# A change to a kernel

A Trainium2 kernel in Tile for eight cores. Each change is traced through the code before it is run; then its result is given, and at the end why.

## The inputs

From the reference program:

~~~python
kernel_name = 'mk_vit_tower_d2_tok_img512_r4_e273f9'
~~~

The reference program's inputs, by name, type and shape, before any split over the cores:

~~~text
x: bfloat16 [128, 2, 104, 104]
L0_tok_gamma: bfloat16 [10, 104, 104]
L0_tok_beta: bfloat16 [10, 104, 104]
L0_tok_W: bfloat16 [128, 10, 8, 8]
L0_tok_b: bfloat16 [128]
L0_attn_positions: bfloat16 [256, 128]
L0_attn_scales: bfloat16 [256]
L0_attn_values: bfloat16 [256, 128]
L0_attn_W_out: bfloat16 [128, 128]
L0_attn_b_out: bfloat16 [128]
L0_ffn_weight: bfloat16 [128, 128]
L1_ffn_router_w: bfloat16 [64, 128]
L1_ffn_bias: bfloat16 [64]
L1_ffn_shared_w_gate: bfloat16 [2, 64, 128]
L1_ffn_shared_w_up: bfloat16 [2, 64, 128]
L1_ffn_shared_w_down: bfloat16 [2, 128, 64]
L1_ffn_w_gate: bfloat16 [64, 64, 128]
L1_ffn_w_up: bfloat16 [64, 64, 128]
L1_ffn_w_down: bfloat16 [64, 128, 64]
~~~

## The kernel

This version passes the check below. Parts that the changes do not touch are left out, as marked.

~~~python
import numpy as np
import concourse.bass as bass
from concourse import mybir
FP = mybir.dt.float32
BF = mybir.dt.bfloat16
HF = mybir.dt.float16
FR = mybir.dt.float32r
AL = mybir.AluOpType
AF = mybir.ActivationFunctionType
AX = mybir.AxisListType
NB = 16
NP = 169
T = NB * NP
U = 338
NU = T // U
TT = 114
TO = (0, 112, 224)
E = 64
CAP = 4056.0
GRP = [list(range(8))]
# ... lines 21 to 24 left out
def kernel(tc, ins, outs):
    nc = tc.nc
    out = outs[0]
    V, S, G, PE, SY = nc.vector, nc.scalar, nc.gpsimd, nc.tensor, nc.sync
    outf = out[:, :, :].rearrange("b t d -> (b t) d")
    mask_np = np.zeros((80, 13, 104), np.float32)
    for s in range(5):
        for dy in range(8):
            m = np.ones((13, 104), np.float32)
# ... lines 34 to 41 left out
            for cc in range(2):
                mask_np[s * 16 + cc * 8 + dy] = m
    ind_np = np.zeros((128, 3, 16), np.float32)
    for p in range(128):
        b, q = p // 8, p % 4
        ind_np[p, 0, b] = 1
        ind_np[p, 1, b] = float(q == 0)
        ind_np[p, 2, b] = float(q == 3)
    utr_np = (np.arange(338)[None, :] >= np.arange(TT)[:, None]).astype(np.float32)
    tri_np = np.zeros((8, 64, 8), np.float32)
    for k in range(8):
        tri_np[k, :, :k] = 1
    vv = np.ones(128) / np.sqrt(128.0)
    cen = np.eye(128) - np.outer(vv, vv)
    w_ = vv.copy()
    w_[127] -= 1.0
    rot = (np.eye(128) - 2.0 * np.outer(w_, w_) / (w_ @ w_)) @ cen
    rot[127, :] = 0
    rot_d = nc.inline_tensor(np.ascontiguousarray(rot.T).astype(np.float32), name="rot_d")
    row_np = np.zeros((1, 512), np.float32)
# ... lines 62 to 65 left out
    ident_d = nc.inline_tensor(np.eye(128, dtype=np.float32), name="ident_d")
    mask_d = nc.inline_tensor(mask_np.reshape(80, 1352).astype(mybir.dt.np(BF)), name="mask_d")
    ind_d = nc.inline_tensor(ind_np.reshape(128, 48), name="ind_d")
    utr_d = nc.inline_tensor(utr_np.astype(mybir.dt.np(BF)), name="utr_d")
    tri_d = nc.inline_tensor(tri_np, name="tri_d")
    scr = nc.dram_tensor("scr", (8, LP), BF)
    gbs = nc.dram_tensor("gbs", (2, 8, 13520), BF)
    gates_d = nc.dram_tensor("gates_d", (E, T), BF)
    SC = float(1.0 / np.sqrt(512.0))
    x = ins["x"]
    with tc.sbuf_pool(name="cst", bufs=1) as C:
        man = {mybir.EngineType.PE, mybir.EngineType.Activation, mybir.EngineType.DVE, mybir.EngineType.Pool}
        pro = tc.manual_schedule()
        pro.__enter__()
        S.preload_act_table_set("natural_log_exp_and_others")
        zt = C.tile([8, GU], BF, name="zt")
        V.memset(zt[:], 0.0)
        SY.dma_start(out=scr[:, GU:LP - GU].rearrange("d (r x) -> d r x", x=104),
                     in_=x[:, :, :, :].rearrange("b c (py dy) x -> dy (b c py) x", dy=8))
        identf = C.tile([128, 128], FP, name="identf")
        identb = C.tile([128, 128], BF, name="identb")
        identh = C.tile([128, 128], HF, name="identh")
        cmat = C.tile([128, 128], FR, name="cmat")
        S.dma_start(out=scr[:, 0:GU], in_=zt[:])
        S.dma_start(out=scr[:, LP - GU:], in_=zt[:])
        for k, nm_ in enumerate(("L0_tok_gamma", "L0_tok_beta")):
            G.dma_start(out=gbs[k].rearrange("d (r x) -> d r x", x=104), in_=ins[nm_][:, :, :].rearrange("c (py dy) x -> dy (c py) x", dy=8))
        G.dma_start(out=identf[:], in_=ident_d[:, :])
        onesm = C.tile([128, 128], BF, name="onesm")
        V.memset(onesm[:], 1.0 / 128)
        onesf = C.tile([128, 128], FP, name="onesf")
# ... lines 97 to 106 stand in the diff
        V.memset(e7[:], 1e-7)
        VW = C.tile([128, 2, 128], HF, name="VW")
        VWc = C.tile([128, 2, 128], HF, name="VWc")
# ... lines 110 to 116 stand in the diff
        WD = C.tile([128, 33, 128], BF, name="WD")
        h = C.tile([128, T], FR, name="h")
        hf = h[:].bitcast(FP)
        x2 = C.tile([128, T], FP, name="x2")
        x4 = C.tile([128, T], HF, name="x4")
        triT = C.tile([64, 8], FP, name="triT")
# ... lines 123 to 130 stand in the diff
            return PS.tile([128, 512], FP, name=n, tag="b", bufs=4)
        def ppc(n):
            return PS.tile([128, 512], FP, name=n, tag="pc", bufs=3)
        def schedule(gens, order):
# ... lines 135 to 151 stand in the diff
            yield
            pv = PS.tile([128, 512], FP, name="pv", tag="v", bufs=1)
            rs_ = W.tile([128, U], FP, name="rs_")
            PE.matmul(pv[:, 0:n], onesm[:], sq[:, 0:n], start=True, stop=True)
# ... lines 156 to 162 stand in the diff
        wap = tc.sbuf_pool(name="wa", bufs=3)
        WA = wap.__enter__()
        cvp = tc.sbuf_pool(name="cv", bufs=1)
        P = cvp.__enter__()
        xs2 = NT.tile([128, 2, 26, 104], BF, name="xs2", tag="nat")
        SY.dma_start(out=xs2[:, 0], in_=x[:, :, :, :].rearrange("b c (q y) x -> (b c q) y x", q=4))
        wn = P.tile([128, 640], BF, name="wn")
        G.dma_start(out=wn[:], in_=ins["L0_tok_W"][:, :, :, :].rearrange("e c a b -> e (c a b)"))
        mk = P.tile([80, 1352], BF, name="mk")
        G.dma_start(out=mk[:], in_=mask_d[:, :])
        ind = P.tile([128, 3, 16], FP, name="ind")
        S.dma_start(out=ind[:], in_=ind_d[:, :].rearrange("p (a b) -> p a b", a=3))
        bcol = P.tile([128, 1], BF, name="bcol")
        G.dma_start(out=bcol[:], in_=ins["L0_tok_b"][:].rearrange("(p o) -> p o", o=1))
        cmr = P.tile([128, 128], FR, name="cmr")
        cmr32 = P.tile([128, 128], FP, name="cmr32")
        G.dma_start(out=cmr32[:], in_=rot_d[:, :])
        row = P.tile([1, 512], FP, name="row")
        G.dma_start(out=row[:], in_=row_d[:, :])
        gam = P.tile([80, 1352], BF, name="gam")
        bet = P.tile([80, 1352], BF, name="bet")
        for k, t_ in enumerate((gam, bet)):
            G.dma_start(out=t_[:], in_=bass.AP(tensor=gbs[:, :, :].tensor, offset=k * 108160, ap=[[1352, 10], [13520, 8], [1, 1352]]))
        xgb = [P.tile([128, 2, 1352], HF, name=f"xgb{i}") for i in range(4)]
        x1b = [P.tile([128, U], HF, name=f"x1b{i}") for i in range(3)]
        wT = P.tile([128, 8, 128], BF, name="wT")
        V.memset(wT[:], 0.0)
# ... lines 190 to 193 left out
        V.tensor_copy(identb[:], identf[:])
        V.tensor_copy(identh[:], identf[:])
        V.tensor_copy(cmr[:], cmr32[:])
        V.tensor_scalar(out=cmat[:], in0=identf[:], scalar1=-1.0 / 128, scalar2=None, op0=AL.add)
        wnv = wn[:].rearrange("e (k dx) -> e k dx", dx=8)
        pw = PS.tile([128, 1024], BF, name="pw", tag="b", bufs=4)
        for dx in range(8):
            PE.transpose(pw[0:80, dx * 128:dx * 128 + 128], wnv[:, :, dx], identb[:])
# ... lines 202 to 210 left out
        SY.dma_start(out=sc1[:], in_=ins["L0_attn_scales"][:].rearrange("(o d) -> o d", o=1).to_broadcast([128, 256]))
        xt = P.tile([80, NB, 1352], BF, name="xt")
        sv = scr[:, :]
        def load_xt(b0, nb):
            for s, (ysh, xsh) in enumerate(((0, 0), (4, -4), (4, 4), (-4, -4), (-4, 4))):
                for cc in range(2):
                    for dyd, nd in (((0, 8),) if s == 0 else ((0, 4), (4, 4))):
                        ysrc = dyd + ysh
                        base = GU + (ysrc // 8) * 104 + xsh + cc * 1352 + b0 * 2704
                        a = bass.AP(tensor=sv.tensor, offset=(ysrc % 8) * LP + base, ap=[[LP, nd], [2704, nb], [1, 1352]])
                        p0 = s * 16 + cc * 8 + dyd
# ... lines 222 to 225 left out
        SY.dma_start(out=triT[:], in_=tri_d[bass.ds(pid, 1), :, :].rearrange("o p f -> (o p) f"))
        SY.dma_start(out=utr[:], in_=utr_d[:, :])
# ... lines 228 to 232 left out
        SY.dma_start(out=rbb[:], in_=ins["L1_ffn_bias"][:].rearrange("(o d) -> o d", o=1).to_broadcast([128, 64]))
        st = P.tile([128, 2, 9], FP, name="st")
        xjunk = NT.tile([128, 26, 104], BF, name="xjunk", tag="nat")
        S.activation(xs2[:, 1], xs2[:, 0], AF.Square, accum_out=st[:, 1, 0:1])
        S.activation(xjunk[:], xs2[:, 0], AF.Copy, accum_out=st[:, 0, 0:1])
        S.copy(wT[0:80].rearrange("p a b -> p (a b)"), pw[0:80, :])
        pt = PS.tile([128, 1024], BF, name="ptw", tag="b", bufs=4)
        for a in range(2):
            PE.transpose(pt[:, a * 128:a * 128 + 128], pn[:, a, :], identb[:])
            PE.transpose(pt[:, 256 + a * 128:384 + a * 128], vn[:, a, :], identb[:])
        PE.transpose(pt[:, 512:640], won[:], identb[:])
        posT = P.tile([128, 256], HF, name="posT")
        onesq = P.tile([128, 256], HF, name="onesq")
        p32 = P.tile([128, 256], FP, name="p32")
        S.activation(p32[:], pt[:, 0:256], AF.Copy, scale=-2.0)
        vT_ = P.tile([128, 384], BF, name="vT_")
        S.copy(vT_[:], pt[:, 256:640])
        p2 = P.tile([128, 256], FP, name="p2")
        G.tensor_tensor(out=p2[:], in0=p32[:], in1=p32[:], op=AL.mult)
        pq = pmid("pq")
        PE.matmul(pq[:, 0:256], cmr32[:], p32[:], start=True, stop=False)
        pp = ppc("pp")
        PE.matmul(pp[0:1, 0:256], onesf[:, 0:1], p2[:], start=True, stop=True)
        prow = P.tile([1, 256], FP, name="prow")
        S.activation(prow[:], pp[0:1, 0:256], AF.Copy, scale=0.25)
        hi = P.tile([1, 256], HF, name="hi")
        S.copy(hi[:], prow[:])
        lo = P.tile([1, 256], FP, name="lo")
        G.tensor_tensor(out=lo[:], in0=prow[:], in1=hi[:], op=AL.subtract)
        PE.matmul(pq[:, 0:256], row[:, 0:128], prow[:], start=False, stop=True)
        def red(i, ysl, xsl):
            V.tensor_reduce(out=st[:, :, i:i + 1], in_=xs2[:, :, ysl, xsl], axis=AX.XY, op=AL.add)
        a4, z4, al = slice(0, 4), slice(100, 104), slice(0, 104)
        y0, y1, ya = slice(0, 4), slice(22, 26), slice(0, 26)
        mid = slice(4, 100)
# ... lines 268 to 279 left out
        V.tensor_tensor(out=st2[:, :, 0:1], in0=s_(1), in1=s_(2), op=AL.add)
        V.tensor_scalar(out=st2[:, :, 1:2], in0=s_(0), scalar1=5.0, scalar2=None, op0=AL.mult)
        V.scalar_tensor_tensor(out=st2[:, :, 0:1], in0=st2[:, :, 0:1], scalar=-2.0, in1=st2[:, :, 1:2], op0=AL.mult, op1=AL.add)
        V.tensor_tensor(out=s_(5), in0=s_(5), in1=s_(6), op=AL.add)
        V.scalar_tensor_tensor(out=st2[:, :, 1:2], in0=s_(3), scalar=-2.0, in1=s_(5), op0=AL.mult, op1=AL.subtract)
        V.tensor_tensor(out=s_(7), in0=s_(7), in1=s_(8), op=AL.add)
        V.scalar_tensor_tensor(out=st2[:, :, 2:3], in0=s_(4), scalar=-2.0, in1=s_(7), op0=AL.mult, op1=AL.subtract)
        for k in range(2):
            V.tensor_scalar(out=rs[:, k, :], in0=ind[:, 0, :], scalar1=st2[:, k, 0:1], scalar2=None, op0=AL.mult)
            V.scalar_tensor_tensor(out=rs[:, k, :], in0=ind[:, 1, :], scalar=st2[:, k, 1:2], in1=rs[:, k, :], op0=AL.mult, op1=AL.add)
            V.scalar_tensor_tensor(out=rs[:, k, :], in0=ind[:, 2, :], scalar=st2[:, k, 2:3], in1=rs[:, k, :], op0=AL.mult, op1=AL.add)
        gm = mk
        V.tensor_tensor(out=gm[:], in0=gam[:], in1=mk[:], op=AL.mult)
        pst = pmid("pst")
        PE.matmul(pst[:, 0:32], onesf[:], rs[:].rearrange("p a b -> p (a b)"), start=True, stop=True)
        mom = P.tile([128, 2, 16], FP, name="mom")
        V.tensor_scalar(out=mom[:].rearrange("p a b -> p (a b)"), in0=pst[:, 0:32], scalar1=1.0 / 108160, scalar2=None, op0=AL.mult)
        nm = P.tile([128, 16], FP, name="nm")
        rst = P.tile([128, 16], FP, name="rst")
        S.copy(posT[:], pq[:, 0:256])
        V.tensor_scalar(out=nm[:], in0=mom[:, 0, :], scalar1=-1.0, scalar2=None, op0=AL.mult)
        V.tensor_tensor(out=rst[:], in0=nm[:], in1=nm[:], op=AL.mult)
        V.tensor_tensor(out=rst[:], in0=mom[:, 1, :], in1=rst[:], op=AL.subtract)
        S.activation(rst[:], rst[:], AF.Ln, bias=e7[:])
        S.activation(rst[:], rst[:], AF.Exp, scale=-0.5)
# ... lines 305 to 308 left out
        pgb = pmid("pgb")
        for dx in range(8):
            PE.matmul(pgb[:, 0:169], wT[0:80, dx, :], gv[:, :, dx::8], start=dx == 0, stop=dx == 7)
        pgb2 = pmid("pgb2")
        for dx in range(8):
            PE.matmul(pgb2[:, 0:169], wT[0:80, dx, :], bv[:, :, dx::8], start=dx == 0, stop=dx == 7)
        def mul_image(b, e_, k=None):
            c = slice(0, 1352) if k is None else slice(k * 676, k * 676 + 676)
            e_.tensor_tensor(out=xgb[b // 2 % 4][0:80, b % 2, c], in0=xt[:, b, c], in1=gm[:, c], op=AL.mult)
        nmr = P.tile([128, 16], FP, name="nmr")
        V.tensor_tensor(out=nmr[:], in0=nm[:], in1=rst[:], op=AL.mult)
        for b, e_ in ((0, V), (1, V), (2, V), (3, G)):
# ... lines 321 to 324 left out
        V.tensor_scalar(out=Wb[:], in0=pgb2[:, 0:169], scalar1=bf32[:, 0:1], scalar2=None, op0=AL.add)
        pro.__exit__(None, None, None)
        def prep():
            yield
            pq2 = pmid("pq2")
# ... lines 330 to 332 left out
            S.copy(onesq[:], pq2[:, 0:256])
            for a in range(2):
                yield
                pv = pmid("pvw")
                PE.matmul(pv[:, 0:128], vT_[:, a * 128:a * 128 + 128], vT_[:, 256:384], start=True, stop=False)
                PE.matmul(pv[:, 0:128], onesm1[:], bo[:], start=False, stop=True)
                yield
                S.copy(VW[:, a, :], pv[:, 0:128])
                yield
                vmean = P.tile([128, 1], FP, name=f"vmean{a}")
                V.tensor_reduce(out=vmean[:], in_=VW[:, a, :], axis=AX.X, op=AL.add)
                V.tensor_scalar(out=vmean[:], in0=vmean[:], scalar1=-1.0 / 128, scalar2=None, op0=AL.mult)
                V.tensor_scalar(out=VWc[:, a, :], in0=VW[:, a, :], scalar1=vmean[:, 0:1], scalar2=None, op0=AL.add)
            yield
            S.copy(scl[:], sc1[:])
            S.copy(rb[:], rbb[:])
        def prep_ffn():
            yield
            wam = P.tile([128, 1], FP, name="wam")
            V.tensor_reduce(out=wam[:], in_=wf[:], axis=AX.X, op=AL.max, apply_absolute_value=True)
            yield
            pa = pmid("pa2")
            PE.transpose(pa[0:1, 0:128], wam[:], identf[:])
            yield
            am1 = P.tile([1, 1], FP, name="am1")
            V.tensor_reduce(out=am1[:], in_=pa[0:1, 0:128], axis=AX.X, op=AL.max)
            V.tensor_scalar(out=am1[:], in0=am1[:], scalar1=1e-12, scalar2=None, op0=AL.max)
            yield
            pb = pmid("pb2")
# ... lines 362 to 365 left out
            V.reciprocal(wsr[:, 1:2], wsr[:, 0:1])
# ... lines 367 to 372 left out
            pr = PS.tile([128, 1024], BF, name="pr", tag="b", bufs=4)
            PE.transpose(pr[:, 0:64], rwn[:], identb[0:64, 0:64])
            yield
            V.tensor_copy(rwT[:], pr[:, 0:64])
        offs = {}
        def pool_images():
            for u in range(NU):
# ... lines 380 to 383 left out
                for k in range(2):
                    b = u * 2 + k
                    G.tensor_scalar(out=off[:, k * 169:k * 169 + 169], in0=Wg[:], scalar1=nmr[:, b:b + 1], scalar2=1.0, op0=AL.mult, op1=AL.mult)
                G.tensor_tensor(out=off[:].rearrange("p (k n) -> p k n", k=2), in0=off[:].rearrange("p (k n) -> p k n", k=2), in1=Wb[:, None, :].to_broadcast([128, 2, 169]), op=AL.add)
                offs[u] = off
                if u >= 2 and u % 2 == 0:
                    for k in range(2):
                        yield
                        mul_image(2 * u + 1, G, k)
        def phase_a(u):
            sl = slice(u * U, (u + 1) * U)
# ... lines 395 to 400 left out
            pcv = pmid("pcv")
# ... lines 402 to 404 left out
            for k in range(2):
                b = u * 2 + k
                V.scalar_tensor_tensor(out=h[:, b * 169:b * 169 + 169], in0=pcv[:, k * 169:k * 169 + 169], scalar=rst[:, b:b + 1], in1=offs[u][:, k * 169:k * 169 + 169], op0=AL.mult, op1=AL.add)
            pc, rs_ = yield from layernorm(sl, U, cmr)
            yield
            x1 = x1b[u % 3]
            V.tensor_tensor(out=x1[0:127], in0=pc[0:127, 0:U], in1=rs_[0:127], op=AL.mult)
            yield
            x1q = WA.tile([128, U], HF, name="x1q")
            G.tensor_tensor(out=x1q[:], in0=x1[:], in1=x1[:], op=AL.mult)
            yield
            pds = [pmid("pd0"), pmid("pd1")]
            dd = WA.tile([TT, 768], FP, name="dd", bufs=4)
            for k in range(3):
                o = pds[k // 2][0:TT, (k % 2) * 256:(k % 2) * 256 + 256]
                PE.matmul(o, x1[:, TO[k]:TO[k] + TT], posT[:], start=True, stop=False)
                PE.matmul(o, x1q[:, TO[k]:TO[k] + TT], onesq[:], start=False, stop=True)
            yield
            V.tensor_scalar(out=dd[:, 0:512], in0=pds[0][0:TT, :], scalar1=1e-18, scalar2=None, op0=AL.max)
            V.tensor_scalar(out=dd[:, 512:768], in0=pds[1][0:TT, 0:256], scalar1=1e-18, scalar2=None, op0=AL.max)
# ... lines 425 to 427 left out
            S.activation(dd[:], dd[:], AF.Exp, scale=0.5)
            yield
            S.activation(dd[:], dd[:], AF.Ln, bias=c01[0:TT])
            yield
            S.activation(dd[:], dd[:], AF.Exp, scale=-1.0)
            yield
            mx = WA.tile([TT, 3], FP, name="mx")
            sm = WA.tile([TT, 3], FP, name="sm")
            for k in range(3):
                ks = slice(k * 256, k * 256 + 256)
                V.tensor_tensor_reduce(out=dd[:, ks], in0=dd[:, ks], in1=scl[0:TT], scale=1.0, scalar=-3.0e38, op0=AL.mult, op1=AL.max, accum_out=mx[:, k:k + 1])
# ... lines 439 to 441 left out
            ee = WA.tile([TT, 768], HF, name="ee")
            for k in range(3):
                ks = slice(k * 256, k * 256 + 256)
                S.activation(ee[:, ks], dd[:, ks], AF.Exp, bias=mx[:, k:k + 1], accum_out=sm[:, k:k + 1])
            yield
            V.reciprocal(sm[:], sm[:])
            yield
            for k in range(3):
                ks = slice(k * 256, k * 256 + 256)
                G.tensor_scalar(out=ee[:, ks], in0=ee[:, ks], scalar1=sm[:, k:k + 1], scalar2=1.0, op0=AL.mult, op1=AL.mult)
            yield
            aT = WA.tile([128, 2, U], HF, name="aT")
            pt = PS.tile([128, 2, 512], HF, name="pt2", tag="b", bufs=4)
            for k in range(3):
                for a in range(2):
                    PE.transpose(pt[:, a, TO[k]:TO[k] + TT], ee[:, k * 256 + a * 128:k * 256 + a * 128 + 128], identh[0:TT, 0:TT])
            yield
            pc = ppc("pc")
            PE.matmul(pc[:, 0:U], cmat[:], h[:, sl], start=True, stop=False)
            yield
            V.tensor_copy(aT[:], pt[:, :, 0:U])
            yield
            for a in range(2):
                PE.matmul(pc[:, 0:U], VWc[:, a, :], aT[:, a, :], start=False, stop=a == 1)
            po = pmid("po0")
            for a in range(2):
                PE.matmul(po[:, 0:U], VW[:, a, :], aT[:, a, :], start=a == 0, stop=a == 1)
            yield
            V.tensor_tensor(out=h[:, sl], in0=hf[:, sl], in1=po[:, 0:U], op=AL.add)
            rs_ = yield from variance(pc, U, True)
            yield
            V.tensor_tensor(out=x2[:, sl], in0=pc[:, 0:U], in1=rs_[:], op=AL.mult)
            yield
            V.tensor_reduce(out=am[:, u:u + 1], in_=x2[:, sl], axis=AX.X, op=AL.max, apply_absolute_value=True)
        wts = (("L1_ffn_w_gate", "L1_ffn_shared_w_gate", WG), ("L1_ffn_w_up", "L1_ffn_shared_w_up", WU), ("L1_ffn_w_down", "L1_ffn_shared_w_down", WD))
        nats = {}
        def load_weights(k):
            nm_, sh_, W_ = wts[k]
            nat = NT.tile([128, 33, 128], BF, name="nat", tag="nat")
            if W_ is WD:
# ... lines 482 to 487 left out
        def background():
            for k in range(3):
                W_ = wts[k][2]
                for j0 in range(0, 33, 8):
# ... lines 492 to 494 left out
                    pt = PS.tile([128, 1024], BF, name="pte", tag="b", bufs=4)
                    for j in range(n):
                        PE.transpose(pt[:, j * 128:j * 128 + 128], nat[:, j0 + j, :], identb[:])
                    ev = (k * 5 + j0 // 8) % 2
                    yield
                    if j0 == 32 and W_ is WD:
                        (V.tensor_scalar_mul if ev else S.mul)(W_[:, 32, :], pt[:, 0:128], 0.5)
                    else:
                        (V.tensor_copy if ev else S.copy)(W_[:, j0:j0 + n, :].rearrange("p a b -> p (a b)"), pt[:, 0:n * 128])
        load_weights(0)
        load_weights(1)
        with tc.manual_schedule(engines=man):
            schedule([phase_a(u) for u in range(2)] + [prep()] + [phase_a(u) for u in range(2, NU)] + [pool_images(), prep_ffn()],
# ... lines 508 to 511 left out
            V.tensor_reduce(out=ax1[:], in_=am[:], axis=AX.X, op=AL.max)
            ev = P.tile([128, 8, 1], FP, name="ev")
            with tc.collective(replica_groups=GRP, shared_outs=[ev[:]], sems=1) as cc:
                (recv,) = cc.sems
                cc.remote_dma_broadcast_einops(ev[:], ax1[:], remote_sem=recv, repeat="R p f -> S p R f")
                cc.wait_inc(recv, 16, acquire=[ev[:]])
            bg = background()
            for _ in range(12):
                next(bg)
            load_weights(2)
            for _ in range(2):
                next(bg)
            amc = P.tile([128, 1], FP, name="amc")
            V.tensor_reduce(out=amc[:], in_=ev[:].rearrange("p a b -> p (a b)"), axis=AX.X, op=AL.max)
            pa = pmid("pa3")
            PE.transpose(pa[0:1, 0:128], amc[:], identf[:])
            g1 = P.tile([1, 1], FP, name="g1")
            V.tensor_reduce(out=g1[:], in_=pa[0:1, 0:128], axis=AX.X, op=AL.max)
            V.tensor_scalar(out=g1[:], in0=g1[:], scalar1=1e-12, scalar2=None, op0=AL.max)
            pb = pmid("pb3")
            PE.matmul(pb[:, 0:1], onesf[0:1, :], g1[:], start=True, stop=True)
            V.tensor_copy(ga[:, 0:1], pb[:, 0:1])
            V.reciprocal(ga[:, 1:2], ga[:, 0:1])
            V.tensor_scalar(out=ga[:, 2:3], in0=ga[:, 1:2], scalar1=448.0, scalar2=None, op0=AL.mult)
            V.tensor_scalar(out=ga[:, 3:4], in0=ga[:, 0:1], scalar1=wcs[:, 0:1], scalar2=1.0 / 448.0, op0=AL.mult, op1=AL.mult)
        cvp.__exit__(None, None, None)
        wap.__exit__(None, None, None)
        rtp = tc.sbuf_pool(name="rt", bufs=1, reuse_waits="tile")
# ... lines 540 to 546 stand in the diff
            hs = h[:, sl]
            hsf = hf[:, sl]
            yield
            xs = WB.tile([128, U], FP, name="xs")
            V.tensor_scalar(out=xs[:], in0=x2[:, sl], scalar1=ga[:, 2:3], scalar2=None, op0=AL.mult)
            xq = WB.tile([128, U], BF, name="xq")
            q_ = e4m3(nc, WB, xq[:], xs, [128, U], "x")
            for d_ in (0.42, 0.42, 0.25):
                yield
                next(q_)
            yield
            po = pmid("pof")
# ... lines 559 to 708 stand in the diff
            chunks.append((c0, n))
            c0 += n
        def gates(c):
# ... lines 712 to 726 stand in the diff
            pos = {}
            todo = []
            def load_gates(c, q):
                c0, n = chunks[c]
                gb8 = P.tile([128, 4, 512], BF, name="gb", bufs=8)
                j = order[q]
                for e in range(2):
                    SY.dma_start(out=gb8[e * 64:e * 64 + 64, :, 0:n], in_=bass.AP(tensor=gd.tensor, offset=(2 * j + e) * T + c0, ap=[[0, 64], [2 * T, 4], [1, n]]))
                gbt[c, j // 4] = gb8
            def up(i):
# ... lines 737 to 744 stand in the diff
                S.activation(sg[:, 0:n], ph[:, 0:n], AF.Silu)
                if i % 4 == 1:
                    us = P.tile([128, 512], BF, name="us")
                    S.copy(us[:, 0:n], pu[:, 0:n])
                    st_[i] = (sg, us, n)
                else:
                    st_[i] = (sg, pu, n)
            def mul(i):
                sg, u_, n = st_[i]
                hu = P.tile([128, 512], BF, name="hu", bufs=LAG + 5)
                V.tensor_tensor(out=hu[:, 0:n], in0=sg[:, 0:n], in1=u_[:, 0:n], op=AL.mult)
                st_[i] = hu
            def gate(i):
                c, q = items[i]
                n = chunks[c][1]
                j = order[q]
# ... lines 761 to 774 stand in the diff
                    return
                m = n // 4
                fT = P.tile([128, 512], BF, name="fT", bufs=2)
                V.tensor_tensor(out=fT[:, 0:n], in0=hf[:, c0:c0 + n], in1=po[:, 0:n], op=AL.add)
# ... lines 779 to 788 stand in the diff
                        cc.remote_dma_broadcast_einops(ev[:], mine[:], remote_sem=recv, repeat="R p f -> S p R f")
                        cc.wait_inc(recv, 16, acquire=[ev[:]])
                def tail3():
                    ov = outf.rearrange("(r t) d -> r t d", r=8)[:, c0:c0 + n, :].rearrange("r (p k) d -> p r (k d)", k=4)
                    SY.dma_start(out=ov, in_=ev[:])
# ... lines 794 to 802 stand in the diff
                        load_gates(*loads[nl])
                        nl += 1
                    if i < NI:
                        up(i)
                    tgt = min(i - 2, NI - 1) if i >= NI else min(i - 2, int((i - LAG) * 1.2))
                    if 0 <= i - 1 < NI:
                        mul(i - 1)
                    k = 0
                    while gt <= tgt and (gt == 0 or k < 3):
# ... lines 812 to 826 stand in the diff
    for _ in e4m3(nc, P, dst, xs, shape, tag):
        pass
def e4m3(nc, P, dst, xs, shape, tag):
    V = nc.vector
    K = float(2 ** 20 + 1)
    Mg = float(1.5 * 2 ** 14)
    d = P.tile(shape, FP, name="qd" + tag)
    V.scalar_tensor_tensor(out=d[:], in0=xs[:], scalar=K, in1=xs[:], op0=AL.mult, op1=AL.subtract)
    yield
    V.scalar_tensor_tensor(out=d[:], in0=xs[:], scalar=K, in1=d[:], op0=AL.mult, op1=AL.subtract)
    yield
    V.tensor_scalar(out=dst, in0=d[:], scalar1=Mg, scalar2=Mg, op0=AL.add, op1=AL.subtract)
    yield
~~~

## The check

Each version is built for the chip and then run in the instruction-level simulator with its race detector on. The run must end, and the outputs must be finite and agree with the reference within bounds. A version can fail by a data race, a semaphore race, a deadlock, NaN or inf, wrong values, a read of memory that it has not written, or a refusal by the build. The simulator fills memory that was never written with NaN and refuses most reads of bytes that still belong to an earlier tile. Tile gives a tile its slot at its first write; tiles of one tag take their slots in the order in which the code first writes them, while other ready work may be reordered; a deadlock over slots is found when the kernel is built.

## Change 1, to the kernel above

~~~diff
--- before.py
+++ after.py
@@ -97,10 +97,10 @@
         V.memset(onesf[:], 1.0)
         onesm1 = C.tile([1, 128], BF, name="onesm1")
         V.memset(onesm1[:], 1.0)
-        zrow = C.tile([1, U], BF, name="zrow")
-        V.memset(zrow[:], 0.0)
         eps5 = C.tile([128, 1], FP, name="eps5")
         V.memset(eps5[:], 1e-5)
+        lsc = C.tile([128, 1], FP, name="lsc")
+        V.memset(lsc[:], float(0.5 * np.log(SC)))
         c01 = C.tile([128, 1], FP, name="c01")
         V.memset(c01[:], 0.1)
         e7 = C.tile([128, 1], FP, name="e7")
@@ -110,7 +110,7 @@
         scl = C.tile([128, 256], FP, name="scl")
         wq = C.tile([128, 128], BF, name="wq")
         wcs = C.tile([128, 1], FP, name="wcs")
-        rwT = C.tile([128, 64], FP, name="rwT")
+        rwT = C.tile([128, 64], BF, name="rwT")
         rb = C.tile([128, 64], FP, name="rb")
         WG = C.tile([128, 33, 128], BF, name="WG")
         WU = C.tile([128, 33, 128], BF, name="WU")
@@ -123,8 +123,6 @@
         am = C.tile([128, NU], FP, name="am")
         ga = C.tile([128, 4], FP, name="ga")
         utr = C.tile([TT, 338], BF, name="utr")
-        onesw = C.tile([TT, 338], BF, name="onesw")
-        V.memset(onesw[:], 1.0)
         psum = tc.psum_pool(name="ps", bufs=2)
         PS = psum.__enter__()
         def pmid(n):
@@ -135,17 +133,17 @@
             for g_ in gens:
                 next(g_)
             for d in order:
-                next(gens[int(d, 16)], None)
+                next(gens[int(d, 36)], None)
             assert all(next(g_, None) is None for g_ in gens)
         work = tc.sbuf_pool(name="wk", bufs=4)
         W = work.__enter__()
-        def layernorm(sl, n, cm):
+        def layernorm(sl, n, cm, bias=0.0):
             yield
             pc = ppc("pc")
             PE.matmul(pc[:, 0:n], cm[:], h[:, sl], start=True, stop=True)
-            rs_ = yield from variance(pc, n)
+            rs_ = yield from variance(pc, n, bias=bias)
             return pc, rs_
-        def variance(pc, n, par=False):
+        def variance(pc, n, par=False, bias=0.0):
             yield
             sq = W.tile([128, U], HF, name="sq")
             S.activation(sq[:, 0:n], pc[:, 0:n], AF.Square)
@@ -156,7 +154,7 @@
             yield
             S.activation(rs_[:, 0:n], pv[:, 0:n], AF.Ln, bias=eps5[:])
             yield
-            S.activation(rs_[:, 0:n], rs_[:, 0:n], AF.Exp, scale=-0.5)
+            S.activation(rs_[:, 0:n], rs_[:, 0:n], AF.Exp, scale=-0.5, bias=bias)
             return rs_
         natp = tc.sbuf_pool(name="nt", bufs=2, side="right")
         NT = natp.__enter__()
@@ -540,7 +538,7 @@
         R = rtp.__enter__()
         wbp = tc.sbuf_pool(name="wb", bufs=3, reuse_waits="tile")
         WB = wbp.__enter__()
-        vT = R.tile([64, T], FP, name="vT")
+        vT = R.tile([64, T], BF, name="vT")
         rk = R.tile([64, T], FP, name="rk")
         def phase_b(u):
             sl = slice(u * U, (u + 1) * U)
@@ -559,150 +557,149 @@
             PE.matmul(po[:, 0:U], wq[:], xq[:], start=True, stop=True)
             yield
             V.scalar_tensor_tensor(out=hs, in0=po[:, 0:U], scalar=ga[:, 3:4], in1=hsf, op0=AL.mult, op1=AL.add)
-            pc, rs_ = yield from layernorm(sl, U, cmat)
-            yield
-            x3 = WB.tile([128, U + 4], HF, name="x3")
+            pc, rs_ = yield from layernorm(sl, U, cmat, lsc[:])
+            yield
+            x3 = x3s[u]
             G.memset(x3[:, U:U + 4], 0.0)
             V.tensor_tensor(out=x3[:, 0:U], in0=pc[:, 0:U], in1=rs_[:], op=AL.mult)
             yield
-            en = WB.tile([86, 4, 170], HF, name="en", bufs=4)
-            xtk = WB.tile([86, 4, 128], HF, name="xtk", bufs=6)
-            pss = [pmid("ps0"), pmid("ps1")]
-            nm2 = WB.tile([86, 4], FP, name="nm2", bufs=4)
+            pc = ppc("pc")
             for b in range(2):
-                for k in range(2):
-                    o = b * 169 + k * 86
-                    PE.matmul(pss[b][0:86, k * 169:k * 169 + 169], x3[:, o:o + 86], x3[:, b * 169:b * 169 + 169], start=True, stop=True, skip_group_check=True)
-            ptk = PS.tile([128, 1024], HF, name="ptk", tag="b", bufs=4)
+                PE.matmul(pc[:, b * 169:b * 169 + 169], cmat[:], h[:, u * U + b * 169:u * U + b * 169 + 169], start=b == 0, stop=False, skip_group_check=True)
             for b in range(2):
-                for k in range(2):
-                    PE.transpose(ptk[0:86, (b * 2 + k) * 128:(b * 2 + k) * 128 + 128], x3[:, b * 169 + k * 86:b * 169 + k * 86 + 86], identh[:])
-            yield
-            for b in range(2):
-                V.tensor_reduce(out=nm2[:, b * 2:b * 2 + 2], in_=pss[b][0:86, 0:338].rearrange("p (k n) -> p k n", k=2), axis=AX.X, op=AL.max, negate=True)
-            yield
-            V.tensor_scalar(out=nm2[:], in0=nm2[:], scalar1=SC, scalar2=None, op0=AL.mult)
-            yield
-            rsum = WB.tile([86, 4], FP, name="rsum", bufs=4)
-            for b in range(2):
-                for k in range(2):
-                    i = b * 2 + k
-                    S.activation(en[:, i, 0:169], pss[b][0:86, k * 169:k * 169 + 169], AF.Exp, scale=SC, bias=nm2[:, i:i + 1], accum_out=rsum[:, i:i + 1])
-            yield
-            S.copy(xtk[:].rearrange("p a b -> p (a b)"), ptk[0:86, 0:512])
-            yield
-            V.reciprocal(rsum[:], rsum[:])
-            yield
-            for i in range(2):
-                G.tensor_scalar(out=en[:, i, 0:169], in0=en[:, i, 0:169], scalar1=rsum[:, i:i + 1], scalar2=1.0, op0=AL.mult, op1=AL.mult)
-            yield
-            for i in range(2, 4):
-                V.tensor_scalar(out=en[:, i, 0:169], in0=en[:, i, 0:169], scalar1=rsum[:, i:i + 1], scalar2=None, op0=AL.mult)
-            yield
-            et = WB.tile([86, 2, 340], HF, name="et")
-            pet = PS.tile([128, 2, 512], HF, name="pet", tag="b", bufs=4)
-            for b in range(2):
-                for k, nn in ((0, 86), (1, 83)):
-                    for r, mn in ((0, 86), (1, 83)):
-                        PE.transpose(pet[0:mn, r, b * 170 + k * 86:b * 170 + k * 86 + nn], en[0:nn, b * 2 + k, r * 86:r * 86 + mn], identh[0:nn, 0:nn])
-            yield
-            pc = ppc("pc")
-            PE.matmul(pc[:, 0:U], cmat[:], hs, start=True, stop=False)
-            yield
-            for r, mn in ((0, 86), (1, 83)):
-                S.copy(et[0:mn, r, :].rearrange("p (b n) -> p b n", b=2)[:, :, 0:169], pet[0:mn, r, 0:340].rearrange("p (b n) -> p b n", b=2)[:, :, 0:169])
-            yield
-            for dst, st0 in ((pc, False), (None, True)):
-                if dst is None:
-                    dst = po = pmid("po1")
-                for b in range(2):
-                    for r, mn in ((0, 86), (1, 83)):
-                        PE.matmul(dst[:, b * 169:b * 169 + 169], xtk[0:mn, b * 2 + r, :], et[0:mn, r, b * 170:b * 170 + 169], start=st0 and r == 0, stop=st0 and r == 1, skip_group_check=True)
-                if not st0:
-                    PE.matmul(pc[:, 0:U], onesm1[:], zrow[:], start=False, stop=True)
-            yield
-            V.tensor_tensor(out=hs, in0=hsf, in1=po[:, 0:U], op=AL.add)
-            rs_ = yield from variance(pc, U, True)
+                if b:
+                    yield
+                for r in range(2):
+                    PE.matmul(pc[:, b * 169:b * 169 + 169], xtks[u][:, b, r, :], ets[u][:, b, r, 0:169], start=False, stop=r == 1, skip_group_check=True)
+            rs_ = yield from variance(pc, U)
             yield
             x4f = WB.tile([128, U], FP, name="x4f")
             V.tensor_tensor(out=x4f[:], in0=pc[:, 0:U], in1=rs_[:], op=AL.mult)
+            yield
+            G.tensor_copy(x4[:, sl], x4f[:])
+            yield
+            xlo = WB.tile([128, U], HF, name="xlo")
+            G.tensor_tensor(out=xlo[:], in0=x4f[:], in1=x4[:, sl], op=AL.subtract)
             yield
             pl = pmid("pl")
             lgt = WB.tile([TT, 3, 64], FP, name="lgt")
             for k in range(3):
-                PE.matmul(pl[0:TT, k * 64:k * 64 + 64], x4f[:, TO[k]:TO[k] + TT], rwT[:], start=True, stop=True)
-            yield
-            G.tensor_copy(x4[:, sl], x4f[:])
-            yield
-            m8 = WB.tile([TT, 3, 8], FP, name="m8", bufs=4)
+                PE.matmul(pl[0:TT, k * 64:k * 64 + 64], x4[:, u * U + TO[k]:u * U + TO[k] + TT], rwT[:], start=True, stop=False)
+                PE.matmul(pl[0:TT, k * 64:k * 64 + 64], xlo[:, TO[k]:TO[k] + TT], rwT[:], start=False, stop=True)
+            yield
+            m8 = WB.tile([TT, 3, 8], FP, name="m8", bufs=8)
             V.tensor_tensor(out=lgt[:], in0=pl[0:TT, 0:192].rearrange("p (a b) -> p a b", a=3), in1=rb[0:TT, None, :].to_broadcast([TT, 3, 64]), op=AL.add)
             yield
             for k in range(3):
                 V.max(m8[:, k, :], lgt[:, k, :])
-            msk = WB.tile([TT, 3, 64], BF, name="msk", bufs=5)
-            eg = WB.tile([TT, 3, 64], FP, name="eg", bufs=4)
-            nmx = WB.tile([TT, 3], FP, name="nmx", bufs=4)
-            zz = WB.tile([TT, 3], FP, name="zz", bufs=4)
-            s6 = WB.tile([TT, 3], FP, name="s6", bufs=4)
-            e6 = WB.tile([TT, 3, 6], FP, name="e6", bufs=4)
-            yield
-            V.tensor_scalar(out=nmx[:].rearrange("p (a b) -> p a b", b=1), in0=m8[:, :, 0:1], scalar1=-1.0, scalar2=None, op0=AL.mult)
-            V.tensor_tensor(out=e6[:], in0=m8[:, :, 0:6], in1=m8[:, :, 0:1].to_broadcast([TT, 3, 6]), op=AL.subtract)
-            yield
-            S.activation(e6[:], e6[:], AF.Exp)
-            for k in range(3):
-                S.activation(eg[:, k], lgt[:, k], AF.Exp, bias=nmx[:, k:k + 1], accum_out=zz[:, k:k + 1])
+            msk = WB.tile([TT, 3, 64], BF, name="msk", bufs=8)
+            eg = WB.tile([TT, 6, 64], FP, name="eg", bufs=8)
+            gn = WB.tile([TT, 3, 64], BF, name="gn", bufs=8)
+            s6 = WB.tile([TT, 6], FP, name="s6", bufs=8)
+            yield
+            G.tensor_tensor(out=eg[:, 3:6], in0=lgt[:], in1=m8[:, :, 0:1].to_broadcast([TT, 3, 64]), op=AL.subtract)
             yield
             V.tensor_tensor(out=msk[:], in0=lgt[:], in1=m8[:, :, 5:6].to_broadcast([TT, 3, 64]), op=AL.is_ge)
             yield
-            V.tensor_reduce(out=s6[:], in_=e6[:], axis=AX.X, op=AL.add)
-            yield
-            V.scalar_tensor_tensor(out=s6[:], in0=zz[:], scalar=1e-9, in1=s6[:], op0=AL.mult, op1=AL.add)
-            yield
-            V.reciprocal(s6[:], s6[:])
-            yield
-            for k in range(3):
-                V.scalar_tensor_tensor(out=eg[:, k], in0=eg[:, k], scalar=s6[:, k:k + 1], in1=msk[:, k], op0=AL.mult, op1=AL.mult)
-            mc, mc2 = mcs[u], mcs[u + 1]
-            yield
-            G.tensor_tensor(out=mc2[:], in0=mc[:], in1=msk[:, 2], op=AL.add)
-            for k in range(2):
-                G.tensor_tensor(out=mc2[0:112, :], in0=mc2[0:112, :], in1=msk[0:112, k], op=AL.add)
-            yield
-            pt = pmid("plT")
-            for k in range(3):
-                PE.transpose(pt[0:64, TO[k]:TO[k] + TT], eg[:, k], identf[0:TT, 0:TT])
-            yield
-            S.copy(vT[:, sl], pt[0:64, 0:U])
-            yield
             prk = pmid("prk")
-            PE.matmul(prk[0:64, 0:U], mc[:], onesw[:, 0:U], start=True, stop=False)
-            PE.matmul(prk[0:64, 0:U], msk[0:112, 0], utr[0:112, 0:U], start=False, stop=False)
+            PE.matmul(prk[0:64, 0:U], msk[0:112, 0], utr[0:112, 0:U], start=True, stop=False)
             PE.matmul(prk[0:64, 112:U], msk[0:112, 1], utr[0:112, 0:U - 112], start=False, stop=False)
             PE.matmul(prk[0:64, 224:U], msk[:, 2], utr[:, 0:U - 224], start=False, stop=True)
             yield
-            S.copy(rk[:, sl], prk[0:64, 0:U])
-        mcs = [WB.tile([TT, 64], BF, name=f"mc{u}", bufs=1) for u in range(NU + 1)]
-        V.memset(mcs[0][:], 0.0)
+            S.activation(eg[:, 0:3], eg[:, 3:6], AF.Exp)
+            nexp.append(u)
+            if len(nexp) == NU:
+                S.preload_act_table_set("silu_and_others")
+            yield
+            G.tensor_tensor(out=eg[:, 3:6], in0=eg[:, 0:3], in1=msk[:], op=AL.mult)
+            yield
+            if u:
+                S.activation(rk[:, sl], prk[0:64, 0:U], AF.Identity, bias=rk[:, u * U - 1:u * U])
+            else:
+                S.copy(rk[:, sl], prk[0:64, 0:U])
+            yield
+            V.tensor_reduce(out=s6[:], in_=eg[:], axis=AX.X, op=AL.add)
+            yield
+            V.scalar_tensor_tensor(out=s6[:, 3:6], in0=s6[:, 0:3], scalar=1e-9, in1=s6[:, 3:6], op0=AL.mult, op1=AL.add)
+            yield
+            V.reciprocal(s6[:, 3:6], s6[:, 3:6])
+            yield
+            G.tensor_tensor(out=gn[:], in0=eg[:, 3:6], in1=s6[:, 3:6].rearrange("p (a b) -> p a b", b=1).to_broadcast([TT, 3, 64]), op=AL.mult)
+            yield
+            pt = PS.tile([128, 1024], BF, name="plT", tag="b", bufs=4)
+            for k in range(3):
+                PE.transpose(pt[0:64, TO[k]:TO[k] + TT], gn[:, k], identb[0:TT, 0:TT])
+            yield
+            S.copy(vT[:, sl], pt[0:64, 0:U])
+        nexp = []
+        x3s = [WB.tile([128, U + 4], HF, name="x3", bufs=NU) for u in range(NU)]
+        ens = [WB.tile([86, 2, 2, 172], HF, name="en", bufs=NU) for u in range(NU)]
+        xtks = [WB.tile([86, 2, 2, 128], HF, name="xtk", bufs=NU) for u in range(NU)]
+        ets = [WB.tile([86, 2, 2, 170], HF, name="et", bufs=NU) for u in range(NU)]
+        def image(u, b):
+            x3, en, xtk, et = x3s[u], ens[u][:, b], xtks[u][:, b], ets[u][:, b]
+            yield
+            pss = pmid("ps0")
+            for k in range(2):
+                o = b * 169 + k * 86
+                PE.matmul(pss[0:86, k * 169:k * 169 + 169], x3[:, o:o + 86], x3[:, b * 169:b * 169 + 169], start=True, stop=True, skip_group_check=True)
+            yield
+            nm2 = WB.tile([86, 2], FP, name="nm2", bufs=16)
+            V.tensor_reduce(out=nm2[:], in_=pss[0:86, 0:338].rearrange("p (k n) -> p k n", k=2), axis=AX.X, op=AL.max, negate=True)
+            yield
+            rsum = WB.tile([86, 2], FP, name="rsum", bufs=16)
+            for k in range(2):
+                S.activation(en[:, k, 0:169], pss[0:86, k * 169:k * 169 + 169], AF.Exp, bias=nm2[:, k:k + 1], accum_out=rsum[:, k:k + 1])
+            yield
+            V.reciprocal(rsum[:], rsum[:])
+            yield
+            G.memset(en[:, :, 169:172], 0.0)
+            for k in range(2):
+                G.tensor_scalar(out=en[:, k, 0:169], in0=en[:, k, 0:169], scalar1=rsum[:, k:k + 1], scalar2=1.0, op0=AL.mult, op1=AL.mult)
+            yield
+            ptk = PS.tile([128, 1024], HF, name="ptk", tag="b", bufs=4)
+            for k in range(2):
+                PE.transpose(ptk[0:86, k * 128:k * 128 + 128], x3[:, b * 169 + k * 86:b * 169 + k * 86 + 86], identh[:])
+            yield
+            pet = PS.tile([128, 1024], HF, name="pet", tag="b", bufs=4)
+            for k, nn in ((0, 86), (1, 83)):
+                for r in range(2):
+                    PE.transpose(pet[0:86, r * 512 + k * 86:r * 512 + k * 86 + nn], en[0:nn, k, r * 86:r * 86 + 86], identh[0:nn, 0:nn])
+            yield
+            S.activation(xtk.rearrange("p a b -> p (a b)"), ptk[0:86, 0:256], AF.Copy, scale=float(SC ** -0.5))
+            yield
+            S.copy(et[:, :, 0:169], pet[0:86, :].rearrange("p (r n) -> p r n", r=2)[:, :, 0:169])
+            if b:
+                yield
+                po = pmid("po1")
+                for b_ in range(2):
+                    for r in range(2):
+                        PE.matmul(po[:, b_ * 169:b_ * 169 + 169], xtks[u][:, b_, r, :], ets[u][:, b_, r, 0:169], start=r == 0, stop=r == 1, skip_group_check=True)
+                yield
+                sl = slice(u * U, (u + 1) * U)
+                V.tensor_tensor(out=h[:, sl], in0=hf[:, sl], in1=po[:, 0:U], op=AL.add)
         with tc.manual_schedule(engines=man):
-            schedule([phase_b(u) for u in range(NU)] + [bg],
-                ('0001010101021021020132103221102310243130224033204554002413054013430141506466315713015821464725522547'
-                 '7228352250333501033611630024300462246146117687414665414852151527700235503387051870615002163276233763'
-                 '2104130460642206564321103524533724121274477351311727654705746653882262828054483684730483548076178586'
-                 '716554333724355671622475641624744356567463537657765355744674567677665577675776667777'))
+            schedule([phase_b(u) for u in range(NU)] + [image(u, b) for u in range(NU) for b in range(2)] + [bg],
+                ('01o0102001231213402032405011034051214251o215230826938249385697886o739894o369735783891a9b28ac9bdac4db'
+                 '5a6ac3be6bde0fccefaadfdbe0afbebdafbcddccfd9c4ff75497fo4oeeeo0e5454gohg6h05go5hijgig1j6gih1hojhigigjb'
+                 'j1hhbgiiijihjjjo06o6o0610671k0l7ok012lk7d1lk2dkkl32l7lf7k1f32kll17kmnlm43nhm4hn0mmm0n2nn4m0m321nn00n'
+                 '2oo51mjj232534523406134l21406l3576n524n7506732563567153767260450331176450576411435364422634452211755'
+                 '0326761424367607550213407713664577246617725362574375773454675676'))
         cnt = R.tile([128, 1], FP, name="cnt")
-        V.memset(cnt[:], 0.0)
-        V.tensor_copy(cnt[0:64, :], rk[:, T - 1:T])
         ev2 = R.tile([128, 8, 1], FP, name="ev2")
-        with tc.collective(replica_groups=GRP, shared_outs=[ev2[:]], sems=1) as cc:
-            (recv,) = cc.sems
-            cc.remote_dma_broadcast_einops(ev2[:], cnt[:], remote_sem=recv, repeat="R p f -> S p R f")
-            cc.wait_inc(recv, 16, acquire=[ev2[:]])
         pre = R.tile([64, 8], FP, name="pre")
         thr = R.tile([64, 1], FP, name="thr")
-        V.tensor_tensor(out=pre[:], in0=ev2[0:64].rearrange("p a b -> p (a b)"), in1=triT[:], op=AL.mult)
-        V.tensor_reduce(out=thr[:], in_=pre[:], axis=AX.X, op=AL.add)
-        V.tensor_scalar(out=thr[:], in0=thr[:], scalar1=-1.0, scalar2=CAP, op0=AL.mult, op1=AL.add)
+        def counts():
+            V.memset(cnt[:], 0.0)
+            V.tensor_copy(cnt[0:64, :], rk[:, T - 1:T])
+            with tc.collective(replica_groups=GRP, shared_outs=[ev2[:]], sems=1) as cc:
+                (recv,) = cc.sems
+                cc.remote_dma_broadcast_einops(ev2[:], cnt[:], remote_sem=recv, repeat="R p f -> S p R f")
+                cc.wait_inc(recv, 16, acquire=[ev2[:]])
+        def thresholds():
+            V.tensor_tensor(out=pre[:], in0=ev2[0:64].rearrange("p a b -> p (a b)"), in1=triT[:], op=AL.mult)
+            V.tensor_reduce(out=thr[:], in_=pre[:], axis=AX.X, op=AL.add)
+            V.tensor_scalar(out=thr[:], in0=thr[:], scalar1=-1.0, scalar2=CAP, op0=AL.mult, op1=AL.add)
         gT = R.tile([64, T], BF, name="gT")
         chunks, c0 = [], 0
         for n in (400, 512, 512, 512, 512, 256):
@@ -712,15 +709,14 @@
             c0, n = chunks[c]
             V.scalar_tensor_tensor(out=gT[:, c0:c0 + n], in0=rk[:, c0:c0 + n], scalar=thr[:, 0:1], in1=vT[:, c0:c0 + n], op0=AL.is_le, op1=AL.mult)
             SY.dma_start(out=gates_d[:, c0:c0 + n], in_=gT[:, c0:c0 + n])
-        gates(0)
         wbp.__exit__(None, None, None)
         natp.__exit__(None, None, None)
-        psum.__exit__(None, None, None)
         order = [32] + list(range(32))
         items = [(c, q) for c in range(len(chunks)) for q in range(33)]
         NI = len(items)
-        LAG = 12
-        with tc.sbuf_pool(name="ew", bufs=4, reuse_waits="tile") as P, tc.psum_pool(name="ep", bufs=2, reuse_waits="tile") as PS:
+        LAG = 20
+        FIRST = 5
+        with tc.sbuf_pool(name="ew", bufs=4, reuse_waits="tile") as P:
             gd = gates_d[:, :]
             st_ = {}
             gbt = {}
@@ -737,8 +733,8 @@
                 c, q = items[i]
                 c0, n = chunks[c]
                 j = order[q]
-                ph = PS.tile([128, 512], FP, name="ph", bufs=3)
-                pu = PS.tile([128, 512], FP, name="pu", bufs=3)
+                ph = ppc("ph")
+                pu = pmid("pu")
                 PE.matmul(ph[:, 0:n], WG[:, j, :], x4[:, c0:c0 + n], start=True, stop=True)
                 PE.matmul(pu[:, 0:n], WU[:, j, :], x4[:, c0:c0 + n], start=True, stop=True)
                 sg = P.tile([128, 512], BF, name="sg")
@@ -761,14 +757,14 @@
                 hu = st_[i]
                 if j < 32:
                     gb = gbt[c, j // 4][:, j % 4, :]
-                    hg = P.tile([128, 512], BF, name="hg", bufs=6)
+                    hg = P.tile([128, 512], BF, name="hg", bufs=8)
                     (G if i % 2 else V).tensor_tensor(out=hg[:, 0:n], in0=hu[:, 0:n], in1=gb[:, 0:n], op=AL.mult)
                     st_[i] = hg
             def down(i, slot):
                 c, q = items[i]
                 c0, n = chunks[c]
                 if q == 0:
-                    pos[c] = PS.tile([128, 512], FP, name="po", bufs=1)
+                    pos[c] = PS.tile([128, 512], FP, name="po", tag="v", bufs=1)
                 po = pos[c]
                 PE.matmul(po[:, 0:n], WD[:, order[q], :], st_[i][:, 0:n], start=q == 0, stop=q == 32)
                 if q < 32:
@@ -779,10 +775,10 @@
                 mine = P.tile([m, 512], BF, name=f"mine{m}", bufs=2)
                 ev = P.tile([m, 8, 512], BF, name=f"evo{m}", bufs=3 if m == 128 else 1)
                 def tail1():
-                    pt = PS.tile([128, 512], BF, name="pt", bufs=1)
+                    pt = PS.tile([128, 1024], BF, name="pt", tag="b", bufs=4)
                     for k in range(4):
                         PE.transpose(pt[0:m, k * 128:k * 128 + 128], fT[:, k:n:4], identb[:])
-                    S.copy(mine[:], pt[0:m, :])
+                    S.copy(mine[:], pt[0:m, 0:512])
                 def tail2():
                     with tc.collective(replica_groups=GRP, shared_outs=[ev[:]], sems=1) as cc:
                         (recv,) = cc.sems
@@ -794,9 +790,13 @@
                 todo.extend([(slot + 2, tail1), (slot + 4, tail2), (slot + 14, tail3)])
             with tc.manual_schedule():
                 loads = [(c, q) for c in range(len(chunks)) for q in range(1, 33, 4)]
-                nl, gt, dn, nc_ = 0, 0, 0, 1
+                nl, gt, dn, nc_ = 0, 0, 0, 0
+                counts()
+                hold = 0
                 for i in range(NI + LAG + 30):
-                    while nc_ < len(chunks) and i >= 33 * nc_ - 28:
+                    if i == FIRST:
+                        thresholds()
+                    while nc_ < len(chunks) and i >= max(33 * nc_ - 22, FIRST):
                         gates(nc_)
                         nc_ += 1
                     while nl < len(loads) and loads[nl][0] * 33 + loads[nl][1] <= i + 18 and loads[nl][0] < nc_:
@@ -812,15 +812,18 @@
                         gate(gt)
                         gt += 1
                         k += 1
-                    while dn < gt - 2 or (i >= NI and dn < gt):
+                    while (dn < gt - 3 or (i >= NI and dn < gt)) and i >= hold:
                         down(dn, i)
                         dn += 1
+                        if dn % 33 == 0:
+                            hold = i + 2
                     for e in [e for e in todo if e[0] <= i]:
                         e[1]()
                         todo.remove(e)
                 assert dn == NI and not todo
         rtp.__exit__(None, None, None)
         work.__exit__(None, None, None)
+        psum.__exit__(None, None, None)
 def quant(nc, P, dst, src, sc, shape, tag):
     xs = P.tile(shape, FP, name="qx" + tag)
     nc.vector.tensor_scalar(out=xs[:], in0=src, scalar1=sc, scalar2=448.0, op0=AL.mult, op1=AL.min)
~~~

### Trace

**1. Hunks, in order.**
- `zrow` goes, `lsc` ([128,1] FP) comes, and `rwT` becomes BF. `onesw` goes.
- `schedule` reads base 36. `layernorm` and `variance` take a bias into the Exp.
- `vT` becomes BF.
- `phase_b` loses its attention part to `image(u, b)`. `x3s`, `ens`, `xtks` and `ets` hold NU = 8 slots each. The logits use `x4` plus `xlo`. The gate arithmetic is repacked into `eg` [TT,6,64], and the carry `mcs` becomes a bias on `rk`.
- The order string is new. The count exchange moves into `counts()` and `thresholds()`.
- The expert loop uses tags "pc", "b" and "v" of pool `ps`, which now closes after `work`. LAG is 20, `hg` has 8 slots, and `hold` is new.

**2. Scaling.** Exp(-0.5·ln v + 0.5·ln SC) is rstd·√SC, so `x3` carries √SC and the products carry SC. `nm2` needs no second factor. `xtk` is divided back by `scale=float(SC ** -0.5)`. Default `bias=0.0` is an immediate. This agrees with the old arithmetic.

**3. Is the accumulation in `pc` sound?** The b=0 matmul has start=True and clears the bank's bits. The b=1 matmul has start=False on columns 169–337, whose bits are clear, so it overwrites, as the Trainium skill states under PSUM. The four attention matmuls then find bits set and add. The b=1 columns receive no second start.

**4. Never-written bytes in `image`.** For r=1 the transpose reads `en` columns 86:172, and `G.memset(en[:, :, 169:172], 0.0)` covers the last three. For k=1 only rows 0:83 are read. `x3` columns reach 1·169+172 = 341 of 342, and the pad 338:342 is memset. Each `pet` half gets columns 0–85 and 86–168 on 86 partitions, and the copy takes 0:169. The odd count of 83 zeroes the following half-word, column 169, which nobody reads. `et` rows 83–85 for r=1 are zero against finite `xtk` rows.

**5. Segments and the order string.** After the first `next`, `phase_b` has 36 segments: 12 writes `x3`, 13 runs the `cmat` matmuls and attention b=0, 14 does b=1, 27 `prk`, 30 `rk`, 36 `vT`. `image` has 9 for b=0 and 11 for b=1 (9 copies `et`, 11 adds into `h`). That makes 8·36 + 8·9 + 8·11 = 448 tokens. The string has 464 characters, leaving 16 for `o`. The yield lines of `background` are partly left out; 15 groups of two minus the 14 already taken give 16. The closing `assert` would pass anyway, since each yield gives None.

**6. Does any image read `x3` or feed `ets` in the wrong order?** Counting by hand:
- `0` reaches 12 immediately before the first `8`; `1` reaches 12 immediately before `a`.
- `2` reaches 12 before `c`, `3` before `e`.
- `8` reaches 9 before `0` reaches 13, and `9` reaches 9 before 0:14. `9` reaches 11 only later, so `pc` takes the old `h`.
- Middle: 3:13 precedes f:11. Although 3:14 follows it, 3:14 does not read `h`.
- Last: m:9 and n:9 precede 7:13, which precedes n:11.

The required order holds at each of these.

**7. PSUM slots in that order.** Tag "b" has 4. At the dense place, `pet9`, `ps a`, `ps b`, `ps c` are live, 9:9 frees one, then d:1 takes it, and a:3 frees again. Tag "pc" has 3: at 0:13 the live ones are units 4, 5 and 0. Tag "v" has 1: 0:17 precedes 6:9. `lgt` has 3: at 3:23 units 1 and 2 are live, 0 having passed 26. These counts produce no cycle.

**8. `rk` carry.** `bias=rk[:, u * U - 1:u * U]` needs unit u−1 first; 0:30 precedes 1:30, and the read column lies outside the written slice. `utr` is inclusive, so the last column is the unit's total. Starting `prk` with all U columns initializes the narrower ones. The later units' tokens were not all counted.

**9. Gates.** `s6` sums six groups; 3:6 becomes zz·1e-9 plus the masked sum, as before. GpSimd operands are all SBUF. `gn` and `plT` are both BF. `rwT` comes from a BF transpose, so BF loses nothing, and `x4`+`xlo` recovers `x4f` to about 22 bits. The silu table load follows the eighth Exp; afterwards that phase issues only Identity and copies on ScalarE.

**10. Expert loop start.** `counts()` precedes `up(0)`. At i=5 `thresholds()` and then `gates(0)` run; loads need `loads[nl][0] < nc_`, so they follow. Load (1,1) is issued at i=16 and wants the slot whose readers, gates 1–4, come at i=21–24. Could SY block in a cycle? Those gates need only chunk-0 loads, all issued by i=11, so SY merely waits. `hu`: after `mul(22)` 23 are live against 25.

**11. `hold`.** `down(32)` occurs at i=50 with gt=37, giving hold=52. At i=52 gt=39, so `hg` 34–38 are five of eight. `po` (one slot) is rewritten after `fT` was emitted. At the end NI=198, gating ends by i=199, and the loop runs to 247, which covers slot+14.

**12. Space, expert phase, bytes per partition, rounded to 32.**
- C: large tiles 52384, the remaining ones about 6500 with `zt` taken as 256 (GU is left out), together about 58880.
- W: 4·(704+1376) = 8320.
- R: 10816+5408+5408+128 = 21760.
- ew: 32768+25600+8192+4096+4096+2048+6144+40960 = 123904.

The sum is about 212860 against about 208 KiB. It fits narrowly, and GU cannot be read. The `phase_b` stage is near 183 KiB.

**13. Weighing.** No traced order, operand or value fails. The riskiest new access is the `cmat` read of `h` at segment 13 against the image's add, closed by the token order of step 6. The remaining doubt is the space total, which hangs on an unseen constant. A pass is expected.

Verdict before the run: it passes the check (chance of passing: 75 in 100).

### Result

The version passed the check.

## Why change 1 passed

A near version deadlocked:

~~~text
concourse.bass_interp.DeadlockException: Deadlock detected!
Tile eg_2112 (needed by I-2139, InstTensorTensor from kernel.py::600) is waiting for a slot of tag 'eg' (without tag= or offset=, a tile's tag is its name) of pool 'wb' (bufs=4); all of that tag's slots are held by eg_1904, eg_1984, eg_2025, eg_2065.
Tile pl_2179 (needed by I-2181, InstMatmult from kernel.py::587) is waiting for a slot of tag 'b' of pool 'ps' (bufs=4); all of that tag's slots are held by prk_2135, prk_2145, prk_2158, prk_2170.
If the tiles on a line above must be live at the same time, raise bufs= for their tag or give some of them another tag.
[cut]
~~~

From that version to this one (the hunks that bear on the fault; 5 others are left out):

~~~diff
--- before.py
+++ after.py
@@ -588,13 +588,13 @@
                 PE.matmul(pl[0:TT, k * 64:k * 64 + 64], xlo[:, TO[k]:TO[k] + TT], rwT[:], start=False, stop=True)
             yield
-            m8 = WB.tile([TT, 3, 8], FP, name="m8", bufs=4)
+            m8 = WB.tile([TT, 3, 8], FP, name="m8", bufs=8)
             V.tensor_tensor(out=lgt[:], in0=pl[0:TT, 0:192].rearrange("p (a b) -> p a b", a=3), in1=rb[0:TT, None, :].to_broadcast([TT, 3, 64]), op=AL.add)
             yield
             for k in range(3):
                 V.max(m8[:, k, :], lgt[:, k, :])
-            msk = WB.tile([TT, 3, 64], BF, name="msk", bufs=5)
-            eg = WB.tile([TT, 6, 64], FP, name="eg", bufs=4)
-            gn = WB.tile([TT, 3, 64], BF, name="gn", bufs=4)
-            s6 = WB.tile([TT, 6], FP, name="s6", bufs=4)
+            msk = WB.tile([TT, 3, 64], BF, name="msk", bufs=8)
+            eg = WB.tile([TT, 6, 64], FP, name="eg", bufs=8)
+            gn = WB.tile([TT, 3, 64], BF, name="gn", bufs=8)
+            s6 = WB.tile([TT, 6], FP, name="s6", bufs=8)
             yield
             G.tensor_tensor(out=eg[:, 3:6], in0=lgt[:], in1=m8[:, :, 0:1].to_broadcast([TT, 3, 64]), op=AL.subtract)
~~~

The place where it could most easily have broken is the `eg` tag. The printed order string keeps seven `eg` tiles live at once.

Counted from the string's end, unit 0's `gn` segment, the last read of its `eg`, is the fifteenth token of the last row. By then the first `eg` write, the Pool subtract into `eg[:, 3:6]`, has come for units 0 to 6; unit 6's is the fourth token of that row. `man` contains Pool, so Pool keeps this order.

With `bufs=4` the fifth subtract needs a slot that an earlier unit's `gn` multiply must free, and the first of these, unit 0's, stands later on the same Pool queue. The message agrees with this: `eg_2112`, needed by an InstTensorTensor, waits while four earlier `eg` tiles hold every slot.

The `pl_2179` line is likely a consequence. ScalarE keeps order too, and the `rk` copies that would free the four `prk` tiles can sit behind the Exp of a blocked `eg`.

In this version `eg = WB.tile([TT, 6, 64], FP, name="eg", bufs=8)` gives each of the NU = 8 units its own slot, so the subtract never waits for one. The deciding rule comes from the code and the message: a slot's release must not stand behind its claimant on an in-order queue.

On a chip. No chip run of this version is shown, and a pass in the simulator leaves that open.

The trace in hindsight. The forecast was right, but the trace never put the `eg` count to the test.

Step 6's order and step 7's "pc" and `lgt` counts hold on recount. Step 7 counts tag "b" only at a dense image stretch, so "These counts produce no cycle" leaves out `eg` and the later `pl`/`prk` stretch.

Step 10 is false at "after `mul(22)` 23 are live against 25". Gates 1 and 2 have run by then and item 0 still waits for `down(0)`, so 21 are live; the conclusion stands.

Steps 5 and 12 lean partly on left-out lines, the yields of `background` and GU. The pass settles the space doubt, and the uncounted `rk` tokens of step 8.

To carry over. When a hand-written issue order interleaves generator units on in-order queues, count for each tag how many first writes precede the oldest tile's last read in that order, and compare this with `bufs`, for SBUF tags as well as PSUM.
